# A change to a kernel

A Trainium2 kernel in raw Bass. Each change is traced through the code before it is run; then its result is given, and at the end why.

## The inputs

From the reference program:

~~~python
kernel_name = 'mk_sandwich_d2_jaxref_r8_4a3301'
~~~

The reference program's inputs, by name, type and shape:

~~~text
L0_attn_x: float32 [2, 1024, 128]
L0_attn_Wq: float32 [512, 128]
L0_attn_Wk: float32 [512, 128]
L0_attn_Wv: float32 [1024, 128]
L0_ffn_gate_w: float32 [8, 128]
L0_ffn_w1: float32 [8, 128, 128]
L0_ffn_b1: float32 [8, 128]
L0_ffn_w2: float32 [8, 128, 128]
L0_ffn_b2: float32 [8, 128]
L0_ffn_w3: float32 [8, 128, 128]
L0_ffn_b3: float32 [8, 128]
L0_ffn_sw1: float32 [256, 128]
L0_ffn_sw2: float32 [256, 128]
L0_ffn_sw3: float32 [128, 256]
L1_attn_Wq: float32 [128, 128]
L1_attn_bq: float32 [128]
L1_attn_Wk: float32 [128, 128]
L1_attn_bk: float32 [128]
L1_attn_Wv: float32 [128, 128]
L1_attn_bv: float32 [128]
L1_attn_Wo: float32 [128, 128]
L1_attn_bo: float32 [128]
L1_ffn_wqkv: float32 [2, 128, 1536]
L1_ffn_q_scale: float32 [2, 64]
L1_ffn_k_scale: float32 [2, 64]
L1_ffn_wo: float32 [2, 512, 128]
L1_ffn_ln_g: float32 [2, 128]
L1_ffn_ln_b: float32 [2, 128]
L1_ffn_w1: float32 [2, 128, 682]
L1_ffn_b1: float32 [2, 682]
L1_ffn_w2: float32 [2, 341, 128]
L1_ffn_b2: float32 [2, 128]
~~~

## The kernel

This version passes the check below. Parts that the changes do not touch are left out, as marked.

~~~python
from contextlib import ExitStack
import concourse.bass as bass
from concourse import mybir
F32 = mybir.dt.float32
BF16 = mybir.dt.bfloat16
U32 = mybir.dt.uint32
U16 = mybir.dt.uint16
ALU = mybir.AluOpType
ACT = mybir.ActivationFunctionType
AX_X = mybir.AxisListType.X
P = 128
D = 128
BATCH, SEQ = 2, 1024
TOK = BATCH * SEQ
TILES = TOK // P
# ... lines 16 to 27 left out
DEPTH, H2, HD2, WIN = 2, 8, 64, 64
INNER = H2 * HD2
# ... lines 30 to 90 left out
class Chain:
    def __init__(self, eng, sem, base=0):
        self.eng, self.sem, self.base, self.n = eng, sem, base, 0
    def link(self, ins):
        ins.then_inc(self.sem, 1)
        self.n += 1
    def settle(self):
        self.eng.wait_ge(self.sem, self.base + self.n)
    def step(self, ins):
        self.link(ins)
        self.settle()
def build(nc, a, out):
    with ExitStack() as ctx:
        def sb(name, shape, dt=F32):
            return ctx.enter_context(nc.sbuf_tensor(name, shape, dt))
        def sem(name):
            return ctx.enter_context(nc.semaphore(name))
# ... lines 108 to 111 left out
        ident = sb("ident", [P, P])
# ... lines 113 to 117 left out
        ps = ctx.enter_context(nc.psum_tensor("ps", [P, 8, CH], F32))
# ... lines 119 to 151 left out
        work2 = sb("work2", [P, DEPTH * 3 * INNER])
# ... lines 153 to 201 left out
        half_c = sb("half_c", [P, 2 * H2])
        ident_b = sb("ident_b", [P, P], BF16)
        mask_b = rel[:, :].bitcast(BF16).rearrange("p (t c) -> p t c", c=P)
        rot_c, at = carve(0, TILES, 2, HD2)
        rot_s, at = carve(at, TILES, 2, HD2)
        base_c, at = carve(at, QT, 2, HD2)
        base_s, at = carve(at, QT, 2, HD2)
        mask_f, at = carve(at, 2, P)
        hT, at = carve(at, WIN + TOK)
        l_qkv, at = carve(at, 3 * INNER)
        l_o, at = carve(at, 4, P)
        l_up, at = carve(at, 2 * HID)
        l_down, at = carve(at, 3, P)
        w4up, at = carve(at, DEPTH, 2 * HID)
        w4down, at = carve(at, DEPTH, 3, P)
        qk_scale, at = carve(at, DEPTH, 2, HD2)
        hq, at = carve(at, 2, P)
        hv, at = carve(at, 2, P)
        assert at <= ARENA
        l_b = sb("l_b", [P, 9])
        ss = sb("ss", [P, 2, 2 * H2])
        d_nm = sb("d_nm", [P, 2, H2])
# ... lines 224 to 230 stand in the diff
            .rearrange("p (n m c) -> p n m c", n=2, m=3)
        d_kq = [q_st[:, :], k_st[:, :]]
        d_sq = v_st[:, :, :].rearrange("p a b -> p (a b)").rearrange("p (n c) -> p n c", n=2)
        pf = probsT[:, :, :, :].rearrange("p a k c -> p (a k c)")
        d_p = pf[:, 0:2048].rearrange("p (n h c) -> p n h c", n=2, h=H2)
        d_pT = pf[:, 2048:3072].rearrange("p (h c) -> p h c", h=H2)
        d_kT = pf[:, 3072:4096].rearrange("p (n m c) -> p n m c", n=2, m=4)
        d_qT = pf[:, 4096:4608].rearrange("p (m c) -> p m c", m=4)
# ... lines 239 to 244 stand in the diff
        s_ld_c = sem("s_ld_c")
        s_ld_z = sem("s_ld_z")
        s_out = sem("s_out")
        s_eps = sem("s_eps")
        s_var = sem("s_var")
        s_sd = sem("s_sd")
        s_hvar = sem("s_hvar")
        s_rs = sem("s_rs")
        s_xn = sem("s_xn")
        s_xTp = sem("s_xTp")
        s_xT = sem("s_xT")
        s_yp = sem("s_yp")
        s_dve = sem("s_dve")
        s_yn = sem("s_yn")
        s_res = sem("s_res")
        s_y = [sem(f"s_y{n}") for n in range(4)]
        s_w0p = sem("s_w0p")
        s_w0t = sem("s_w0t")
        s_a_wst = sem("s_a_wst")
        s_a_projq = sem("s_a_projq")
        s_a_projk = sem("s_a_projk")
# ... lines 266 to 342 left out
        s_d_go = sem("s_d_go")
        s_d_wst = sem("s_d_wst")
        s_d_wa = sem("s_d_wa")
        s_d_hq = sem("s_d_hq")
        s_d_hv = sem("s_d_hv")
        s_d_qkp = sem("s_d_qkp")
        s_d_vp = sem("s_d_vp")
        s_d_m = sem("s_d_m")
        s_d_sq = sem("s_d_sq")
        s_d_ss = sem("s_d_ss")
        s_d_cl = sem("s_d_cl")
        s_d_rn = sem("s_d_rn")
        s_d_add = sem("s_d_add")
        s_d_kq = sem("s_d_kq")
        s_d_qkt = sem("s_d_qkt")
        s_d_qT = sem("s_d_qT")
        s_d_kT = sem("s_d_kT")
        s_d_v = sem("s_d_v")
        s_d_vs = sem("s_d_vs")
        s_d_s = sem("s_d_s")
        s_d_nm = sem("s_d_nm")
# ... lines 364 to 370 stand in the diff
        s_d_o = sem("s_d_o")
        s_d_oT = sem("s_d_oT")
        s_d_w = sem("s_d_w")
        s_d_z = sem("s_d_z")
        s_d_chain = sem("s_d_chain")
        s_f_hT = sem("s_f_hT")
        s_f_go = sem("s_f_go")
        s_f_hp = sem("s_f_hp")
        s_f_var = sem("s_f_var")
        s_f_sd = sem("s_f_sd")
        s_f_xn = sem("s_f_xn")
        s_f_xp = sem("s_f_xp")
        s_f_yT = sem("s_f_yT")
        s_f_g = sem("s_f_g")
        s_f_a = sem("s_f_a")
        s_f_ge = sem("s_f_ge")
        s_f_u = sem("s_f_u")
        s_f_y = sem("s_f_y")
        s_f_z = sem("s_f_z")
        s_d_init = sem("s_d_init")
        STACK = 16 * 9
        block = ctx.enter_context(nc.Block())
        @block.sync
        def _(sp):
# ... lines 395 to 397 left out
            sp.dma_start(ident[:, :], a["c_ident"]).then_inc(s_ld_w0, 16)
# ... lines 399 to 426 left out
            def c_stack(s):
# ... lines 428 to 433 left out
                for part, times in enumerate((3, 3, 2)):
# ... lines 435 to 437 left out
                    sp.dma_start(c_q2[buf][r:r + HD1 * times, :, :].rearrange("p j n -> p (j n)"),
                                 q.unsqueeze(0).to_broadcast([times, HD1, 4 * SEQ])).then_inc(s_c_stack[buf], 16)
# ... lines 440 to 485 left out
        def exists(t, shift):
            return not isinstance(t, int) or 0 <= t + shift < TILES
# ... lines 488 to 496 left out
        def _(pe):
            def norm_in(k):
                for g in range(NCH):
                    pe.wait_ge(s_xn, NCH * k + g + 1)
                    for i in range(4):
                        ins = pe.transpose(ps[:, g, i * P:(i + 1) * P], xn[:, 4 * g + i, :], ident[:, :])
                    ins.then_inc(s_xTp, 1)
            def norm_out(k, src=yT):
                for g in range(NCH):
                    for i in range(4):
                        t = 4 * g + i
                        ins = pe.transpose(ps[:, g, i * P:(i + 1) * P], src[:, t * P:(t + 1) * P], ident[:, :])
                    ins.then_inc(s_yp, 1)
            pe.wait_ge(s_ld_w0, 16 * 4)
            for g in range(4):
                for i in range(4):
                    ins = pe.transpose(ps[:, 4 + g, i * P:(i + 1) * P], wnat[:, 4 * g + i, :], ident[:, :])
# ... lines 514 to 516 left out
            for g in range(9):
# ... lines 518 to 521 left out
                if g == 8:
                    ins = pe.transpose(ps[:, 4, 0:STRIP], gnat[:, :], ident[0:STRIP, 0:STRIP])
                else:
                    for i in range(min(4, 30 - 4 * g)):
                        ins = pe.transpose(ps[:, 4 + g % 4, i * P:(i + 1) * P], fnat[:, 4 * g + i, :], ident[:, :])
# ... lines 527 to 567 left out
            with pe.Fori(0, PAIRS) as p:
                for b in range(BATCH):
# ... lines 570 to 586 left out
                    def turn(u):
                        pe.wait_ge(s_a_norm, n0 + u + 1)
                        for half, free in ((0, s_a_evA), (1, s_a_evB)):
                            pe.wait_ge(free, NU + n0 + u + 1)
                            for i in range(4):
                                kt = 4 * half + i
                                ins = pe.transpose(ps[:, 4 + half, i * P:(i + 1) * P],
                                                   probs[:, u % NPB, kt * P:(kt + 1) * P], ident[:, :])
                            ins.then_inc(s_a_trans, 1)
                    for i in range(QT):
# ... lines 597 to 602 left out
                        elif i == 1:
# ... lines 604 to 606 left out
                        elif i == 2:
# ... lines 608 to 690 left out
            def half_out(b):
# ... lines 692 to 696 left out
                for g in range(HALF):
                    for i in range(4):
                        t = QT * b + 4 * g + i
                        ins = pe.transpose(ps[:, 5 + g, i * P:(i + 1) * P], yT[:, t * P:(t + 1) * P], ident[:, :])
                    ins.then_inc(s_yp, 1)
            def half_in(b):
                for g in range(HALF):
# ... lines 704 to 706 left out
                    for i in range(4):
                        ins = pe.transpose(ps[:, 5 + g, i * P:(i + 1) * P], xn[:, QT * b + 4 * g + i, :], ident[:, :])
# ... lines 709 to 736 left out
            for g in range(NCH):
                if g >= 2:
                    pe.wait_ge(s_gT, g - 1)
                for i in range(4):
                    ins = pe.transpose(ps[0:STRIP, 6 + g % 2, i * P:(i + 1) * P], G[:, 4 * g + i, :], ident[:, :])
# ... lines 742 to 796 left out
            def c_turn_max(s):
                pe.wait_ge(s_c_max, UNITS * (s + 1))
                pe.transpose(ps[0:STRIP, 3, 0:P], cmax[:, s % 2, :], ident[:, :]).then_inc(s_c_maxT, 1)
# ... lines 800 to 833 left out
            def c_turn_out(s):
                pe.wait_ge(s_c_o, 2 * (s + 1))
                for qt in range(QT):
                    ins = pe.transpose(ps[:, 6 + qt // 4, (qt % 4) * P:(qt % 4 + 1) * P],
                                       c_o[:, qt * P:(qt + 1) * P], ident[:, :])
                ins.then_inc(s_c_back, 1)
            def c_join(c):
# ... lines 841 to 844 left out
                for i in range(4):
                    ins = pe.transpose(ps[:, c % 2, i * P:(i + 1) * P], c_on[:, 4 * c + i, :], ident[:, :])
# ... lines 847 to 889 left out
            with pe.Fori(0, DEPTH) as l:
                T0 = TILES * l
                def proj_qk(t, par):
                    n = T0 + t
                    pe.wait_ge(s_d_hq, n + 1)
                    if exists(t, -1):
                        pe.wait_ge(s_d_m, n)
                        pe.wait_ge(s_d_sq, n)
                    for i in range(2):
                        ins = pe.matmul(ps[:, i, :], hq[:, par, :], l_qkv[:, i * INNER:(i + 1) * INNER],
                                        start=True, stop=True)
                    ins.then_inc(s_d_qkp, 1)
                def step(t, par):
                    n = T0 + t
                    if exists(t, 0):
                        pe.wait_ge(s_d_kq, n + 1)
                        if exists(t, -2):
                            pe.wait_ge(s_d_pTa, n - 1)
                            pe.wait_ge(s_d_pT, n - 1)
                        for i in range(2 * 4):
                            ins = pe.transpose(ps[:, 4 + i // 4, (i % 4) * P:(i % 4 + 1) * P],
                                               d_kq[par][:, i * P:(i + 1) * P], ident[:, :])
                        ins.then_inc(s_d_qkt, 1)
# ... lines 913 to 919 stand in the diff
                                  start=True, stop=True).then_inc(s_d_vp, 1)
                        pe.wait_ge(s_d_qT, n + 1)
                        pe.wait_ge(s_d_kT, n + 1)
                    if exists(t, 0):
                        if exists(t, -1):
                            pe.wait_ge(s_d_e, n)
                        for i in range(2):
                            pe.matmul(ps[:, 6 + i, :].rearrange("p (h c) -> p h c", c=P), ident_b[:, :],
                                      mask_b[:, bass.ds(t, 1), :].to_broadcast([P, 4, P]),
                                      start=True, stop=False, skip_group_check=True)
                        for h in range(H2):
                            r, m = HD2 * (h % 2), h // 2
                            o = ps[:, 6 + h % 2, m * P:(m + 1) * P]
                            pe.matmul(o[0:WIN, 0:WIN], d_qT[r:r + HD2, m, 0:WIN], d_kT[r:r + HD2, par, m, 0:WIN],
                                      start=False, stop=False, skip_group_check=True)
                            pe.matmul(o[0:WIN, WIN:P], d_qT[r:r + HD2, m, 0:WIN], d_kT[r:r + HD2, 1 - par, m, WIN:P],
                                      start=False, stop=False, skip_group_check=True)
                            ins = pe.matmul(o[WIN:P, :], d_qT[r:r + HD2, m, WIN:P], d_kT[r:r + HD2, par, m, :],
# ... lines 938 to 954 stand in the diff
                        ins.then_inc(s_d_w, 1)
                    if exists(t, 3):
                        proj_qk(t + 3, 1 - par)
                    if exists(t, -1):
                        pe.wait_ge(s_d_pTa, n)
                        pe.wait_ge(s_d_pT, n)
# ... lines 961 to 967 stand in the diff
                                ins = pe.matmul(ps[r:r + HD2, 2, m * P + i * WIN:m * P + (i + 1) * WIN],
                                                v[:, 1 - par, h * HD2:(h + 1) * HD2],
# ... lines 970 to 975 stand in the diff
                proj_qk(1, 1)
                proj_qk(2, 0)
                walk(pe, step, TILES + 2)
                pe.wait_ge(s_f_hT, l + 1)
                for g in range(NCH):
                    for i in range(4):
                        t = 4 * g + i
                        ins = pe.transpose(ps[:, g, i * P:(i + 1) * P], hT[:, WIN + t * P:WIN + (t + 1) * P],
                                           ident[:, :])
                    ins.then_inc(s_f_hp, 1)
                for g in range(NCH):
                    pe.wait_ge(s_f_xn, NCH * l + g + 1)
                    for i in range(4):
                        ins = pe.transpose(ps[:, 4 + g, i * P:(i + 1) * P], xn[:, 4 * g + i, :], ident[:, :])
                    ins.then_inc(s_f_xp, 1)
                def down(c):
                    for m, (r, n) in enumerate(M1):
                        pe.wait_ge(s_f_u, 3 * NCH * l + 3 * c + m + 1)
                        if m == 0 and c >= 2:
                            pe.wait_ge(s_f_z, NCH * l + c - 1)
                        ins = pe.matmul(ps[:, 6 + c % 2, :], l_down[0:n, m, :], gbuf[0:n, c % 2, m, :],
# ... lines 997 to 1016 left out
        def _(dve):
            ch = Chain(dve, s_dve)
            def normalise_stats(n, src):
                for t in range(TILES):
                    ch.link(dve.bn_stats(stats[:, t, :], src(t)))
                ch.settle()
# ... lines 1023 to 1026 left out
                ch.step(dve.reciprocal(rstd[:, :], sd[:, :]))
            def norm_in(k):
# ... lines 1029 to 1033 left out
                for t in range(TILES):
                    ins = dve.tensor_scalar(xn[:, t, :], x_sb[:, t, :], mv[:, t, 0:1], rstd[:, t:t + 1],
                                            ALU.subtract, ALU.mult)
                    if t % 4 == 3:
                        ins.then_inc(s_xn, 1)
            def norm_out(k):
# ... lines 1040 to 1044 left out
                for t in range(TILES):
                    ins = dve.tensor_scalar(xn[:, t, :], ps[:, t // 4, (t % 4) * P:(t % 4 + 1) * P],
                                            mv[:, t, 0:1], rstd[:, t:t + 1], ALU.subtract, ALU.mult)
# ... lines 1048 to 1051 left out
            dve.sem_inc(s_a_evB, NU + 1)
            dve.sem_inc(s_a_oadd, 1)
            dve.wait_ge(s_ld_x, 16 * BATCH)
            norm_in(0)
            for g, dst in enumerate((w0q[:, 0:4, :], w0k[:, 0:4, :], w0v[:, 0:2, :], w0v[:, 2:4, :])):
                dve.wait_ge(s_w0p, g + 1)
                ch.link(dve.tensor_copy(dst, ps[:, 4 + g, :].rearrange("p (n c) -> p n c", n=dst.shape[1])))
            ch.settle()
# ... lines 1060 to 1062 left out
            for g in range(9):
# ... lines 1064 to 1069 left out
                elif g < 8:
# ... lines 1071 to 1089 left out
            def add_out(n, b, qc):
# ... lines 1091 to 1093 left out
                dve.tensor_tensor(y, ps[:, 6 + qc, :], y, ALU.add).then_inc(s_a_oadd, 1)
# ... lines 1095 to 1097 left out
            with dve.Fori(0, PAIRS) as p:
                for b in range(BATCH):
# ... lines 1100 to 1106 left out
                    def rrecip(u):
                        dve.wait_ge(s_a_exp, n0 + u + 1)
                        dve.reciprocal(rrow[:, u:u + 1], rowsum[:, u:u + 1]).then_inc(s_a_rrow, 1)
                        dve.wait_ge(s_a_rrow, n0 + u + 1)
                        dve.tensor_scalar(probs[:, u % NPB, :], probs[:, u % NPB, :], rrow[:, u:u + 1], None,
                                          ALU.mult).then_inc(s_a_norm, 1)
# ... lines 1113 to 1138 left out
            dve.sem_inc(s_y[0], 1)
# ... lines 1140 to 1142 left out
            def per_token(v):
                return v.unsqueeze(2).to_broadcast([P, TILES, E0])
            dve.wait_ge(s_logits, 1)
            ch.step(dve.tensor_reduce(gmax[:, :], lg, AX_X, ALU.max))
            dve.tensor_tensor(gw[:, 0], lg, per_token(gmax[:, :]), ALU.subtract).then_inc(s_gshift, 1)
            dve.wait_ge(s_gexp, 1)
            ch.step(dve.tensor_reduce(gsum[:, :], gw[:, 1], AX_X, ALU.add))
            ch.step(dve.reciprocal(gmax[:, :], gsum[:, :]))
            ch.step(dve.tensor_tensor(gw[:, 2], gw[:, 1], per_token(gmax[:, :]), ALU.mult))
            for t in range(TILES):
                ch.link(dve.max(gw[:, 3, t, :], gw[:, 2, t, :]))
            ch.settle()
            for t in range(TILES):
                ch.link(dve.max_index(top_i[:, t, :], gw[:, 3, t, :], gw[:, 2, t, :]))
            ch.settle()
            ch.step(dve.tensor_copy(gw[:, 4], top_i[:, :, :]))
            for r in range(2):
                ch.link(dve.tensor_tensor(gw[:, 5 + r], iota8[:, :, :], per_token(gw[:, 4, :, r]), ALU.is_equal))
            ch.settle()
            ch.step(dve.tensor_tensor(G[:, :, 24:32], gw[:, 5], gw[:, 6], ALU.add))
            gb = e_sg[:, 0, 0:3 * TILES * E0 // 2].bitcast(BF16).rearrange("p (n t e) -> p n t e", t=TILES, e=E0)
            rest = gw[:, 2]
            for r in range(3):
                ch.step(dve.tensor_copy(gb[:, r], rest))
                ch.step(dve.tensor_copy(G[:, :, 8 * r:8 * r + 8], gb[:, r]))
                if r < 2:
                    ch.step(dve.tensor_tensor(gw[:, 5 + r], rest, gb[:, r], ALU.subtract))
                    rest = gw[:, 5 + r]
            dve.sem_inc(s_G, 1)
            def shared(k):
                dve.wait_ge(s_sh_u, k + 1)
                dve.wait_ge(s_sh_silu, k + 1)
                dve.tensor_tensor(e_sh[:, k % 2, :], ps[:, 2 + k % 2, :], e_sg[:, k % 2, :], ALU.mult)\
                   .then_inc(s_sh_h, 1)
            def scale(k):
# ... lines 1178 to 1181 left out
                dve.tensor_tensor(e_xs[:, k % 2, :], ps[:, 0, :], xT[:, c * CH:(c + 1) * CH], ALU.mult)\
                   .then_inc(s_e_xs, 1)
            def product(k):
# ... lines 1185 to 1188 left out
                dve.scalar_tensor_tensor(out=e_t[:, k % 2, :], in0=ps[:, 4, :], scalar=fb[:, e, 1:2],
                                         in1=e_t3[:, k % 2, :], op0=ALU.add, op1=ALU.mult).then_inc(s_e_t, 1)
            def units(k0, k1, piece):
                for k in range(k0, k1):
# ... lines 1193 to 1199 left out
                    dve.scalar_tensor_tensor(out=e_t3[:, k % 2, :], in0=ps[:, 3, :], scalar=fb[:, e, 2:3],
                                             in1=e_mask[:, k % 2, :], op0=ALU.add, op1=ALU.mult).then_inc(s_e_t3, 1)
# ... lines 1202 to 1204 left out
            def half_stats(b, g, src, wait):
                for i in range(4):
                    if i == 0:
                        dve.wait_ge(*wait)
                    ch.link(dve.bn_stats(stats[:, QT * b + 4 * g + i, :], src(g, i)))
            def half_aggr(b):
                ch.settle()
# ... lines 1212 to 1220 left out
            def half_norm(b, g):
                dve.wait_ge(s_rs, 2 * (2 * b + 1))
                for i in range(4):
                    t = QT * b + 4 * g + i
                    ins = dve.tensor_scalar(xn[:, t, :], turned_y(g, i), mv[:, t, 0:1], rstd[:, t:t + 1],
                                            ALU.subtract, ALU.mult)
# ... lines 1227 to 1230 left out
            dve.tensor_tensor(bias_y[:, :], ps[:, 5, 0:1], b3o[:, :], ALU.add).then_inc(s_c_by, 1)
            dve.tensor_copy(ident_b[:, :], ident[:, :]).then_inc(s_c_by, 1)
# ... lines 1233 to 1245 left out
            def half_xn(b, g):
                dve.wait_ge(s_rs, 2 * (2 * b + 2))
                for i in range(4):
                    t = QT * b + 4 * g + i
                    ins = dve.tensor_scalar(xn[:, t, :], x_sb[:, t, :], mv[:, t, 0:1], rstd[:, t:t + 1],
                                            ALU.subtract, ALU.mult)
# ... lines 1252 to 1268 left out
            def c_max(u):
# ... lines 1270 to 1278 left out
                dve.tensor_tensor_reduce(c_dump[u % 2][:, 0:w], s2, rel[:, SEQ - w:SEQ], 1.0, -3.0e38,
                                         ALU.add, ALU.max, cmax[:, s % 2, m:m + 1]).then_inc(s_c_max, 1)
            def c_divide(s):
                g, b = s % GROUPS, s // GROUPS
                o = ps[:, 6:8, :].rearrange("p n (t j e) -> p (n t) j e", j=4, e=STRIP)
                dve.wait_ge(s_c_back, s + 1)
                dve.reciprocal(c_l[:, :, :], o[:, :, :, HD1]).then_inc(s_c_on, 1)
                dve.wait_ge(s_c_on, 2 * s + 1)
                dve.tensor_tensor(c_on[:, b * QT:(b + 1) * QT, 4 * HD1 * g:4 * HD1 * (g + 1)]
                                  .rearrange("p t (j e) -> p t j e", j=4), o[:, :, :, 0:HD1],
                                  c_l[:, :, :].unsqueeze(3).to_broadcast([P, QT, 4, HD1]), ALU.mult)\
                   .then_inc(s_c_on, 1)
            for u in range(UNITS * SEQS):
                c_max(u)
                if u == 1:
                    in_stats(1, 0)
                if u == 3:
                    in_stats(1, 1)
                    half_aggr(1)
                for s in range(SEQS - 2):
                    if DONE[u - 1] <= NPARTS * (s + 1) + 5 < DONE[u]:
                        c_divide(s)
            c_divide(SEQS - 2)
            c_divide(SEQS - 1)
            norm_out(2)
            norm_in(3)
# ... lines 1305 to 1310 stand in the diff
            for b in range(BATCH):
                ch.link(dve.tensor_copy(mask_b[:, b * QT, :], mask_f[:, 0, :]))
            ch.settle()
# ... lines 1314 to 1319 stand in the diff
                T0 = TILES * l
                lch = Chain(dve, s_d_chain, PER_LAYER * l)
                def shift():
                    lch.link(dve.tensor_copy(hT[0:64, WIN:WIN + TOK], xT[0:64, :]))
                    for b in range(BATCH):
                        lch.link(dve.tensor_copy(hT[64:P, WIN + b * SEQ + 1:WIN + (b + 1) * SEQ],
                                                 xT[64:P, b * SEQ:(b + 1) * SEQ - 1]))
                    lch.settle()
                dve.sem_inc(s_d_layer, 1)
                lch.link(dve.tensor_copy(l_b[:, :], b4[:, l, :]))
                shift()
                dve.sem_inc(s_d_wst, 1)
                dve.tensor_scalar(hq[:, 0, :], hT[:, WIN:WIN + P], 0.0, None, ALU.add).then_inc(s_d_hq, 1)
                dve.tensor_scalar(hq[:, 1, :], hT[:, WIN + P:WIN + 2 * P], 0.0, None, ALU.add).then_inc(s_d_hq, 1)
                sc = qk_scale[:, l, :, :]
                for b in range(BATCH):
                    t0 = b * QT
                    for n in range(2):
                        lch.link(dve.tensor_tensor(rot_c[:, t0:t0 + QT, n, :], base_c[:, :, n, :],
                                                   sc[:, n:n + 1, :].to_broadcast([P, QT, HD2]), ALU.mult))
                        for half in range(2):
                            d, e = 32 * half, 32 * (1 - half)
                            lch.link(dve.tensor_tensor(rot_s[:, t0:t0 + QT, n, d:d + 32], base_s[:, :, n, d:d + 32],
                                                       sc[:, n:n + 1, e:e + 32].to_broadcast([P, QT, 32]), ALU.mult))
                lch.settle()
                def copy_hq(t, par):
                    if exists(t, -2):
                        dve.wait_ge(s_d_qkp, T0 + t - 1)
                    dve.tensor_scalar(hq[:, par, :], hT[:, bass.ds(WIN + t * P, P)], 0.0, None, ALU.add)\
                       .then_inc(s_d_hq, 1)
                def copy_hv(t, par):
                    if exists(t, -2):
                        dve.wait_ge(s_d_vp, T0 + t - 1)
                    dve.tensor_scalar(hv[:, par, :], hT[:, bass.ds(WIN + t * P, P)], 0.0, None, ALU.add)\
                       .then_inc(s_d_hv, 1)
                def rotate(t, par):
                    n = T0 + t
                    qk = ps[:, 0:2, :].rearrange("p n (h d) -> p n h d", d=HD2)
                    mA = d_mA[:, par, :].rearrange("p (n h d) -> p n h d", n=2, d=HD2)
                    mB = d_mB[:, par, :].rearrange("p (n h d) -> p n h d", n=2, d=HD2)
                    def heads(v):
                        return v.rearrange("p t n d -> p n t d").to_broadcast([P, 2, H2, v.shape[3]])
                    dve.wait_ge(s_d_sq, n + 1)
                    if exists(t, -2):
                        dve.wait_ge(s_d_add, n - 1)
                    dve.tensor_tensor(mA, qk, heads(rot_c[:, bass.ds(t, 1), :, :]), ALU.mult)
                    for d, e in ((0, 32), (32, 0)):
                        ins = dve.tensor_tensor(mB[:, :, :, d:d + 32], qk[:, :, :, e:e + 32],
                                                heads(rot_s[:, bass.ds(t, 1), :, d:d + 32]), ALU.mult)
                    ins.then_inc(s_d_m, 1)
                def norms(t, par):
                    n = T0 + t
                    dve.tensor_reduce(ss[:, par, :], d_sq[:, par, :].rearrange("p (h d) -> p h d", d=HD2),
                                      AX_X, ALU.add).then_inc(s_d_ss, 1)
                    dve.wait_ge(s_d_ss, n + 1)
# ... lines 1375 to 1391 stand in the diff
                                          AX_X, ALU.max).then_inc(s_d_nm, 1)
                        dve.wait_ge(s_d_nm, n + 1)
                        dve.scalar_tensor_tensor(out=d_nm8[:, par, :].rearrange("p (c m) -> p c m", c=2),
                                                 in0=d_nm[:, par, :].rearrange("p (c m) -> p c m", c=2), scalar=-1.0,
# ... lines 1396 to 1417 stand in the diff
                copy_hv(0, 0)
                rotate(1, 1)
                norms(1, 1)
                copy_hq(3, 1)
                walk(dve, step, TILES + 2)
                dve.wait_ge(s_d_z, T0 + TILES + 1)
                shift()
                dve.sem_inc(s_f_hT, 1)
                for t in range(TILES):
                    if t % 4 == 0:
                        dve.wait_ge(s_f_hp, NCH * l + t // 4 + 1)
                    lch.link(dve.bn_stats(stats[:, t, :], ps[:, t // 4, (t % 4) * P:(t % 4 + 1) * P]))
                lch.settle()
                dve.sem_inc(s_f_go, 1)
                for t in range(TILES):
                    ins = dve.bn_aggr(mv[:, t, :], stats[:, t, :])
                ins.then_inc(s_f_var, 1)
                dve.wait_ge(s_f_sd, l + 1)
                lch.step(dve.reciprocal(rstd[:, :], sd[:, :]))
                for t in range(TILES):
                    ins = dve.tensor_scalar(xn[:, t, :], ps[:, t // 4, (t % 4) * P:(t % 4 + 1) * P],
                                            mv[:, t, 0:1], rstd[:, t:t + 1], ALU.subtract, ALU.mult)
                    if t % 4 == 3:
                        ins.then_inc(s_f_xn, 1)
                def add_down(c):
                    dve.wait_ge(s_f_y, NCH * l + c + 1)
                    z = xT[:, c * CH:(c + 1) * CH]
                    dve.scalar_tensor_tensor(out=z, in0=ps[:, 6 + c % 2, :], scalar=l_b[:, 6:7], in1=z,
                                             op0=ALU.add, op1=ALU.add).then_inc(s_f_z, 1)
                for c in range(NCH):
                    for m, (r, n) in enumerate(M1):
# ... lines 1449 to 1451 left out
                        dve.scalar_tensor_tensor(out=gbuf[0:n, c % 2, m, :], in0=ps[0:n, 3 + m, :],
                                                 scalar=l_b[0:n, m:m + 1], in1=gbuf[0:n, c % 2, m, :],
                                                 op0=ALU.add, op1=ALU.mult).then_inc(s_f_u, 1)
# ... lines 1455 to 1461 left out
        def _(act):
            def norm_in(k):
                act.wait_ge(s_var, (1, 3, 0, 5)[k])
                act.activation(sd[:, :], mv[:, :, 1], ACT.Sqrt, bias=eps_c[:, 0:1]).then_inc(s_sd, 1)
                for g in range(NCH):
                    act.wait_ge(s_xTp, NCH * k + g + 1)
                    act.copy(xT[:, g * CH:(g + 1) * CH], ps[:, g, :]).then_inc(s_xT, 1)
# ... lines 1469 to 1471 left out
            act.sem_inc(s_a_evA, NU + 1)
            act.wait_ge(s_eps, 1)
            norm_in(0)
            def a_evac_q(m):
                act.wait_ge(s_a_projq, m)
                act.copy(q_st[:, :].rearrange("p (n c) -> p n c", n=2), ps[:, 0:2, :]).then_inc(s_a_q, 1)
            def a_evac_v(m, b):
                act.wait_ge(s_a_projv0, m)
                act.copy(a_v[b][:, 0:4, :].rearrange("p (n k) c -> p n (k c)", n=2), ps[:, 0:2, :])\
# ... lines 1481 to 1484 left out
            with act.Fori(0, PAIRS) as p:
                for b in range(BATCH):
# ... lines 1487 to 1495 left out
                    def copy_out(u):
                        act.wait_ge(s_a_trans, 2 * (n0 + u) + 1)
                        c, q = u // 4, (u // 2 % 2) * P
                        act.copy(a_pT[:, c % 2, u % 2, 0:4, q:q + P],
# ... lines 1500 to 1523 left out
            def shared_out(c):
                act.wait_ge(s_sh_z, c + 1)
                act.copy(yT[:, c * CH:(c + 1) * CH], ps[:, 4, :]).then_inc(s_sh_y, 1)
            def mask(k):
# ... lines 1528 to 1530 left out
                act.copy(e_mask[:, k % 2, :], ps[:, 1, :]).then_inc(s_e_mask, 1)
# ... lines 1532 to 1541 left out
            def half_in(b, g):
                n = NCH * 2 + HALF * b + g
                act.wait_ge(s_xTp, n + 1)
                act.copy(xT[:, b * SEQ + g * CH:b * SEQ + (g + 1) * CH], ps[:, 5 + g, :]).then_inc(s_xT, 1)
# ... lines 1546 to 1550 left out
            def c_part0(b, w):
                act.wait_ge(s_c_fl, 4 * b + 2 * w + 2)
                act.copy(c_part[b][:, w, 0, :], c_fl[b][w]).then_inc(s_c_p0, 1)
            def c_part1(b, w):
                act.wait_ge(s_c_r1, 2 * b + w + 1)
                act.copy(c_part[b][:, w, 1, :], c_fl[b][w]).then_inc(s_c_p1, 1)
            def c_value(b, g):
                act.wait_ge(s_c_projv, 2 * b + g + 1)
                act.copy(v_nat[:, QT * b + 4 * g:QT * b + 4 * g + 4, :].rearrange("p k c -> p (k c)"), ps[:, 5 + g, :])\
# ... lines 1560 to 1565 left out
            for g in range(NCH):
                act.wait_ge(s_gTp, g + 1)
                act.copy(gT[:, g * CH:(g + 1) * CH], ps[0:STRIP, 6 + g % 2, :]).then_inc(s_gT, 1)
# ... lines 1569 to 1622 left out
            def c_out(s):
                if s >= 1:
                    act.wait_ge(s_c_back, s)
                for bank in range(2):
                    act.wait_ge(s_c_pv, QT * s + 4 * bank + 4)
                    act.copy(c_o[:, bank * CH:(bank + 1) * CH], ps[:, 6 + bank, :]).then_inc(s_c_o, 1)
            def c_join(c):
                act.wait_ge(s_c_onT, c + 1)
                act.copy(c_oT[:, c * CH:(c + 1) * CH], ps[:, c % 2, :]).then_inc(s_c_oT, 1)
# ... lines 1632 to 1637 left out
                for c in range(DONE[u], DONE[u + 1]):
                    c_soft(c)
                    if c >= NPARTS and c % NPARTS == 3:
                        c_out(c // NPARTS - 1)
                    if c == NPARTS * (SEQS - 1) + 20:
                        c_join(0)
                        c_join(1)
            c_out(SEQS - 1)
            c_join(2)
            c_join(3)
            act.wait_ge(s_c_yc, NCH)
            act.sem_inc(s_y[2], 1)
            norm_out(2)
            norm_in(3)
            with act.Fori(0, DEPTH) as l:
                T0 = TILES * l
                def square(t, par):
                    if exists(t, -2):
                        act.wait_ge(s_d_ss, T0 + t - 1)
                    act.wait_ge(s_d_qkp, T0 + t + 1)
                    act.activation(d_sq[:, par, :], ps[:, 0:2, :].rearrange("p n c -> p (n c)"), ACT.Square)\
# ... lines 1659 to 1673 stand in the diff
                            act.wait_ge(s_d_vs, n)
                        act.copy(d_va[:, par, :], ps[:, 3, :])
                        act.copy(d_vs[0:WIN, par, :], ps[0:WIN, 3, :]).then_inc(s_d_v, 1)
                    if exists(t, -1):
                        act.wait_ge(s_d_pt, n)
                        act.copy(d_pT[:, 0:4, :].rearrange("p h c -> p (h c)"), ps[:, 4, :]).then_inc(s_d_pTa, 1)
                    if exists(t, 0):
                        act.wait_ge(s_d_nm8, n + 1)
                        for h in range(H2):
                            hd = 2 * (h % 4) + h // 4
                            ins = act.activation(d_p[:, par, h, :], ps[:, 6 + h // 4, (h % 4) * P:(h % 4 + 1) * P],
                                                 ACT.Exp, bias=d_nm8[:, par, h:h + 1],
                                                 scale=d_rn[:, par, hd:hd + 1],
                                                 accum_out=d_sum[:, par, h:h + 1])
                        ins.then_inc(s_d_e, 1)
                    if exists(t, 3):
                        square(t + 3, 1 - par)
                act.wait_ge(s_d_layer, l + 1)
                act.sem_inc(s_d_go, 1)
                act.copy(l_qkv, w4qkv[:, l, :])
                act.copy(l_up, w4up[:, l, :])
                for m, (r, n) in enumerate(M1):
                    act.copy(l_down[0:n, m, :], w4down[0:n, l, m, :])
                act.copy(l_o, w4o[:, l, :, :]).then_inc(s_d_wa, 1)
# ... lines 1698 to 1717 left out
        def _(pool):
# ... lines 1719 to 1722 left out
            def norm_out(k):
                for g in range(NCH):
                    x = x_sb[:, 4 * g:4 * g + 4, :]
                    pool.wait_ge(s_yn, NCH * k + g + 1)
                    pool.tensor_tensor(x, x, xn[:, 4 * g:4 * g + 4, :], ALU.add).then_inc(s_res, 1)
# ... lines 1728 to 1737 left out
            pool.tensor_scalar(b3s[:, :], b3n[:, 0:1], HD1 ** -0.5, None, ALU.mult).then_inc(s_c_w, 1)
# ... lines 1739 to 1744 left out
            pool.sem_inc(s_e_y, 2)
# ... lines 1746 to 1749 left out
            def gather(k):
# ... lines 1751 to 1756 left out
                pool.tensor_tensor(y, y, e_t[:, k % 2, :], ALU.add).then_inc(s_e_y, 1)
            def half_rstd(b, n):
                half = slice(QT * b, QT * (b + 1))
                pool.wait_ge(s_hvar, 2 * b + n)
                pool.tensor_scalar(rstd[:, half], mv[:, half, 1], EPS, None, ALU.add).then_inc(s_rs, 1)
                pool.wait_ge(s_rs, 2 * (2 * b + n) - 1)
                pool.tensor_tensor(rstd[:, half], rstd[:, half], half_c[:, 0:QT], ALU.pow).then_inc(s_rs, 1)
            def half_res(b, g):
# ... lines 1765 to 1767 left out
                pool.tensor_tensor(x, x, xn[:, t:t + 4, :], ALU.add).then_inc(s_res, 1)
            def half_xn(b, g):
                if g == 0:
                    pool.wait_ge(s_rs, 2 * (2 * b + 2))
                for i in range(4):
                    t = QT * b + 4 * g + i
                    ins = pool.tensor_scalar(xn[:, t, :], x_sb[:, t, :], mv[:, t, 0:1], rstd[:, t:t + 1],
                                             ALU.subtract, ALU.mult)
# ... lines 1776 to 1819 left out
            def c_split(s):
                pool.wait_ge(s_c_neg, s + 1)
                if s >= 1:
                    pool.wait_ge(s_c_mout, 16 * s)
                pool.tensor_copy(c_np[:, 0, :], c_nm[:, :]).then_inc(s_c_split, 1)
                pool.wait_ge(s_c_split, 4 * s + 1)
                pool.tensor_tensor(c_nm[:, :], c_nm[:, :], c_np[:, 0, :], ALU.subtract).then_inc(s_c_split, 1)
                pool.wait_ge(s_c_split, 4 * s + 2)
                pool.tensor_copy(c_np[:, 1, :], c_nm[:, :]).then_inc(s_c_split, 1)
                pool.wait_ge(s_c_split, 4 * s + 3)
                pool.tensor_tensor(c_np[:, 2, :], c_nm[:, :], c_np[:, 1, :], ALU.subtract).then_inc(s_c_split, 1)
            for s in range(SEQS):
                c_split(s)
                if 2 <= s + 1 < SEQS:
                    pool.wait_ge(s_c_pv, QT * s)
                    c_values(s + 1)
            norm_out(2)
            pool.wait_ge(s_d_init, 1)
            with pool.Fori(0, DEPTH) as l:
                T0 = TILES * l
                def unit_norm(t, par):
# ... lines 1841 to 1846 stand in the diff
                    pool.wait_ge(s_d_add, n + 1)
                    pool.wait_ge(s_d_rn, n + 1)
                    v = kq[:, INNER:2 * INNER].rearrange("p (h d) -> p h d", d=HD2)
# ... lines 1850 to 1860 stand in the diff
                unit_norm(1, 1)
                walk(pool, step, TILES)
            norm_out(3)
def _constants():
    import numpy as np
    f = np.float32
    c = {"c_ident": np.eye(128, dtype=f)}
    e, part, r = np.meshgrid(np.arange(E0), np.arange(2), np.arange(STRIP), indexing="ij")
    pick = np.where(part == 0, (r < 24) & (r % 8 == e), r == 24 + e).astype(f)
    c["c_sel"] = np.ascontiguousarray(np.broadcast_to(pick.transpose(2, 0, 1)[..., None], (STRIP, E0, 2, P)))
    c["c_iota8"] = np.ascontiguousarray(np.broadcast_to(np.arange(E0, dtype=f), (P, TILES, E0)))
    p, k = np.arange(P)[:, None], np.arange(SEQ)[None, :] - (SEQ - P)
    c["c_rel"] = np.where(k <= p, 0.0, -1e32).astype(f)
    def bits(x):
        u = np.ascontiguousarray(x, dtype=f).view(np.uint32)
        return ((u + 0x7FFF + ((u >> 16) & 1)) >> 16).astype(np.uint16)
    def value(u):
        return (u.astype(np.uint32) << 16).view(f)
    far = np.zeros((2, FAR + 3, H1, SEQ), dtype=f)
    rest = np.power(f(2.0 ** (-8.0 / H1)), np.arange(1, H1 + 1, dtype=f)).astype(f)
    at = np.arange(SEQ)
    for part in range(3):
# ... lines 1883 to 1893 left out
    half = np.arange(0, HD2, 2, dtype=f)
    pos = np.arange(SEQ, dtype=f)
    angle = pos[:, None] * (f(1.0) / np.power(f(10000.0), half / f(HD2)))[None, :]
    base = (half + f(0.4 * HD2)) / f(1.4 * HD2)
    scale = np.power(base[None, :], ((pos - SEQ // 2) / f(WIN // 2))[:, None])
# ... lines 1899 to 1903 left out
    seen = (q % WIN <= k) & (k <= q % WIN + WIN)
    first = seen & ~((q < WIN) & (k < WIN))
    swap = lambda m: np.where(q < WIN, np.roll(m, WIN, axis=1), m)
# ... lines 1907 to 1957 left out
~~~

## The check

Each version is built for the chip and then run in the instruction-level simulator with its race detector on. The run must end, and the outputs must be finite and agree with the reference within bounds. A version can fail by a data race, a semaphore race, a deadlock, NaN or inf, wrong values, a read of memory that it has not written, or a refusal by the build. The simulator fills memory that was never written with NaN and refuses most reads of bytes that still belong to an earlier tile.

## Change 1, to the kernel above

~~~diff
--- before.py
+++ after.py
@@ -224,7 +224,8 @@
         d_nm8 = sb("d_nm8", [P, 2, H2])
         d_rn = sb("d_rn", [P, 2, 2 * H2])
         d_sum = sb("d_sum", [P, 2, H2])
-        d_rr = sb("d_rr", [P, 2, H2])
+        d_rr = sb("d_rr", [P, INNER])
+        ones_c = sb("ones_c", [P, 1])
         d_mA = probs[:, 0:2, :]
         d_mB = probs[:, 2:4, :]
         gbuf = probs[:, :, :].rearrange("p n c -> p (n c)")[:, 0:2 * 3 * CH]\
@@ -239,6 +240,7 @@
         d_o = pf[:, 4608:5632].rearrange("p (n m c) -> p n m c", n=2, m=4)
         d_va = pf[:, 5632:6656].rearrange("p (n c) -> p n c", n=2)
         d_vs = pf[:, 6656:7680].rearrange("p (n c) -> p n c", n=2)
+        d_R = pf[:, 7680:8192]
         s_ld_x = sem("s_ld_x")
         s_ld_w0 = sem("s_ld_w0")
         s_ld_f = sem("s_ld_f")
@@ -364,7 +366,8 @@
         s_d_nm8 = sem("s_d_nm8")
         s_d_e = sem("s_d_e")
         s_d_rr = sem("s_d_rr")
-        s_d_p = sem("s_d_p")
+        s_d_R = sem("s_d_R")
+        s_d_Rc = sem("s_d_Rc")
         s_d_pt = sem("s_d_pt")
         s_d_pT = sem("s_d_pT")
         s_d_pTa = sem("s_d_pTa")
@@ -913,7 +916,7 @@
                     if exists(t, 0):
                         pe.wait_ge(s_d_hv, n + 1)
                         if exists(t, -2):
-                            pe.wait_ge(s_d_z, n - 1)
+                            pe.wait_ge(s_d_Rc, n - 1)
                         if exists(t, -1):
                             pe.wait_ge(s_d_v, n)
                         pe.matmul(ps[:, 3, :], hv[:, par, :], l_qkv[:, 2 * INNER:3 * INNER],
@@ -938,17 +941,15 @@
                                             start=False, stop=True, skip_group_check=True)
                         ins.then_inc(s_d_s, 1)
                     if exists(t, -1):
-                        pe.wait_ge(s_d_p, n)
+                        pe.wait_ge(s_d_e, n)
                         for h in range(H2):
                             ins = pe.transpose(ps[:, 4 + h // 4, (h % 4) * P:(h % 4 + 1) * P],
                                                d_p[:, 1 - par, h, :], ident[:, :])
                         ins.then_inc(s_d_pt, 1)
                     if exists(t, -2):
-                        pe.wait_ge(s_d_oT, n - 1)
+                        pe.wait_ge(s_d_oT, n)
                         if exists(t, 0):
                             pe.wait_ge(s_d_v, n + 1)
-                        elif t == TILES + 1:
-                            pe.wait_ge(s_d_z, n - 1)
                         for m in range(4):
                             ins = pe.matmul(ps[:, 3, 0:P], l_o[:, m, :], d_o[:, par, m, :],
                                             start=(m == 0), stop=(m == 3))
@@ -961,7 +962,7 @@
                         pe.wait_ge(s_d_vs, n)
                         pe.wait_ge(s_d_v, n)
                         if exists(t, -2):
-                            pe.wait_ge(s_d_oT, n - 1)
+                            pe.wait_ge(s_d_oT, n)
                         for h in range(H2):
                             r, m = HD2 * (h % 2), h // 2
                             for i, v in enumerate((d_vs, d_va)):
@@ -970,6 +971,15 @@
                                                 d_pT[:, 4 * (h % 2) + m, i * WIN:(i + 1) * WIN], start=True, stop=True,
                                                 skip_group_check=True)
                         ins.then_inc(s_d_o, 1)
+                    if exists(t, -1):
+                        pe.wait_ge(s_d_rr, n)
+                        if exists(t, 0):
+                            pe.wait_ge(s_d_v, n + 1)
+                        if exists(t, -2):
+                            pe.wait_ge(s_d_z, n)
+                        for m in range(4):
+                            ins = pe.transpose(ps[:, 3, m * P:(m + 1) * P], d_rr[:, m * P:(m + 1) * P], ident[:, :])
+                        ins.then_inc(s_d_R, 1)
                 pe.wait_ge(s_d_wa, l + 1)
                 pe.wait_ge(s_d_wst, l + 1)
                 proj_qk(0, 0)
@@ -1305,6 +1315,7 @@
             ch.link(dve.memset(hT[:, :], 0.0))
             ch.link(dve.memset(d_vs[:, 0, :], 0.0))
             ch.link(dve.memset(d_kT[:, :, :, :], 0.0))
+            ch.link(dve.memset(ones_c[:, :], 1.0))
             dve.wait_ge(s_ld_r, 16 * 3)
             ch.link(dve.tensor_copy(mask_b, mask_f[:, 1:2, :].to_broadcast([P, TILES, P])))
             ch.settle()
@@ -1314,6 +1325,7 @@
             dve.wait_ge(s_ld_d, 16 * 31)
             dve.wait_ge(s_xT, NCH * 4)
             dve.sem_inc(s_d_z, 1)
+            dve.sem_inc(s_d_oT, 1)
             dve.sem_inc(s_d_init, 1)
             PER_LAYER = 36
             with dve.Fori(0, DEPTH) as l:
@@ -1375,17 +1387,13 @@
                     dve.tensor_scalar(ss[:, par, :], ss[:, par, :], 1e-24, None, ALU.max).then_inc(s_d_cl, 1)
                 def step(t, par):
                     n = T0 + t
-                    if exists(t, 0):
-                        if exists(t, -1):
-                            dve.wait_ge(s_d_v, n)
-                            if exists(t, -2):
-                                dve.wait_ge(s_d_o, n - 1)
-                            dve.tensor_scalar(d_vs[WIN:P, par, :], d_va[WIN:P, 1 - par, :], 0.0, None, ALU.add)\
-                               .then_inc(s_d_vs, 1)
-                        else:
-                            dve.sem_inc(s_d_vs, 1)
                     if exists(t, 2):
                         rotate(t + 2, par)
+                    if exists(t, -2):
+                        dve.wait_ge(s_d_o, n - 1)
+                        dve.wait_ge(s_d_Rc, n - 1)
+                        dve.tensor_tensor(d_o[:, par, :, :].rearrange("p m c -> p (m c)"), ps[:, 2, :], d_R,
+                                          ALU.mult).then_inc(s_d_oT, 1)
                     if exists(t, 0):
                         dve.wait_ge(s_d_s, n + 1)
                         dve.tensor_reduce(d_nm[:, par, :], ps[:, 6:8, :].rearrange("p n (h c) -> p (n h) c", c=P),
@@ -1396,22 +1404,25 @@
                                                  in1=d_rn[:, par, 0:H2].rearrange("p (m c) -> p c m", c=2),
                                                  op0=ALU.mult, op1=ALU.mult).then_inc(s_d_nm8, 1)
                     if exists(t, -1):
+                        dve.wait_ge(s_d_e, n)
+                        if exists(t, -2):
+                            dve.wait_ge(s_d_R, n - 1)
+                        dve.reciprocal(d_rr[:, :].rearrange("p (m c d) -> p c m d", m=4, c=2),
+                                       d_sum[:, 1 - par, :].rearrange("p (c m) -> p c m", c=2).unsqueeze(3)
+                                       .to_broadcast([P, 2, 4, HD2])).then_inc(s_d_rr, 1)
                         dve.wait_ge(s_d_pt, n)
                         dve.tensor_copy(d_pT[:, 4:8, :].rearrange("p h c -> p (h c)"), ps[:, 5, :])\
                            .then_inc(s_d_pT, 1)
-                    if exists(t, 2):
-                        norms(t + 2, par)
                     if exists(t, -2):
                         dve.wait_ge(s_d_w, n - 1)
                         z = xT[:, bass.ds((t - 2) * P, P)]
                         dve.tensor_tensor(z, ps[:, 3, 0:P], z, ALU.add).then_inc(s_d_z, 1)
+                    if exists(t, 2):
+                        norms(t + 2, par)
                     if exists(t, 4):
                         copy_hq(t + 4, par)
                     if exists(t, 1):
                         copy_hv(t + 1, 1 - par)
-                    if exists(t, 0):
-                        dve.wait_ge(s_d_e, n + 1)
-                        dve.reciprocal(d_rr[:, par, :], d_sum[:, par, :]).then_inc(s_d_rr, 1)
                 rotate(0, 0)
                 norms(0, 0)
                 copy_hq(2, 0)
@@ -1659,15 +1670,16 @@
                        .then_inc(s_d_sq, 1)
                 def step(t, par):
                     n = T0 + t
+                    if exists(t, -2):
+                        act.wait_ge(s_d_R, n - 1)
+                        if exists(t, -3):
+                            act.wait_ge(s_d_oT, n - 1)
+                        act.copy(d_R, ps[:, 3, :]).then_inc(s_d_Rc, 1)
                     if exists(t, 0):
                         act.wait_ge(s_d_qkt, n + 1)
                         act.copy(d_qT, ps[:, 4, :].rearrange("p (m c) -> p m c", m=4)).then_inc(s_d_qT, 1)
                         act.copy(d_kT[:, par, :, :], ps[:, 5, :].rearrange("p (m c) -> p m c", m=4))\
                            .then_inc(s_d_kT, 1)
-                    if exists(t, -2):
-                        act.wait_ge(s_d_o, n - 1)
-                        act.copy(d_o[:, par, :, :], ps[:, 2, :].rearrange("p (m c) -> p m c", m=4))\
-                           .then_inc(s_d_oT, 1)
                     if exists(t, 0):
                         act.wait_ge(s_d_vp, n + 1)
                         if exists(t, -1):
@@ -1841,6 +1853,8 @@
                     n = T0 + t
                     kq = d_kq[par]
                     pool.wait_ge(s_d_m, n + 1)
+                    if exists(t, -2):
+                        pool.wait_ge(s_d_qkt, n - 1)
                     pool.tensor_tensor(kq, d_mA[:, par, :], d_mB[:, par, :], ALU.add).then_inc(s_d_add, 1)
                     pool.wait_ge(s_d_cl, n + 1)
                     pool.tensor_tensor(d_rn[:, par, :], ss[:, par, :], half_c[:, :], ALU.pow).then_inc(s_d_rn, 1)
@@ -1850,11 +1864,16 @@
                     pool.tensor_tensor(v, v, d_rn[:, par, H2:2 * H2].unsqueeze(2).to_broadcast([P, H2, HD2]), ALU.mult)\
                         .then_inc(s_d_kq, 1)
                 def step(t, par):
-                    if exists(t, 0):
-                        v = d_p[:, par, :, :]
-                        pool.wait_ge(s_d_rr, T0 + t + 1)
-                        pool.tensor_tensor(v, v, d_rr[:, par, :].unsqueeze(2).to_broadcast([P, H2, P]), ALU.mult)\
-                            .then_inc(s_d_p, 1)
+                    n = T0 + t
+                    if exists(t, -1):
+                        pool.wait_ge(s_d_v, n)
+                        if exists(t, -2):
+                            pool.wait_ge(s_d_o, n - 1)
+                        v = d_va[WIN:P, 1 - par, :]
+                        pool.tensor_tensor(d_vs[WIN:P, par, :], v, ones_c[WIN:P, 0:1].to_broadcast([P - WIN, INNER]),
+                                           ALU.mult).then_inc(s_d_vs, 1)
+                    else:
+                        pool.sem_inc(s_d_vs, 1)
                     if exists(t, 2):
                         unit_norm(t + 2, par)
                 unit_norm(0, 0)
~~~

### Trace

1. The hunks, in order.
- `d_rr` grows from `[P, 2, H2]` to `[P, INNER]`, single slot; `ones_c [P, 1]` is new. This adds under 2 KiB per partition.
- `d_R = pf[:, 7680:8192]` is new, after `d_vs`.
- `s_d_p` goes; `s_d_R` and `s_d_Rc` come.
- PE, V projection: the bank 3 wait becomes `s_d_Rc, n - 1`.
- PE, transposes of P wait on `s_d_e, n`; the W and PV matmuls wait on `s_d_oT, n`; the `s_d_z` wait for the last trip goes.
- PE, new: four transposes of `d_rr` into bank 3, increment `s_d_R`.
- DVE init: memset of `ones_c`, one increment of `s_d_oT`.
- DVE step: the `d_vs` copy leaves; the `d_o` multiply enters; the reciprocal moves to tile t-1 and writes 512 columns; `norms` moves after the z add.
- ACT step: the `d_o` copy leaves; the `d_R` copy enters.
- Pool `unit_norm`: new wait on `s_d_qkt`. Pool step: the probability scaling and its `s_d_rr` wait leave; the `d_vs` copy enters.

2. Does the seeded `s_d_oT` agree with its waits? The seed is 1, and DVE adds one at t = 2..17. After step t the value is 1 + T0 + (t-1) = n. PE waits for `n` before W and PV at step t, meaning tile t-2. At l=1, t=2 the value needed is 18 = 1 + 16 + 1. ACT waits for `n - 1` before overwriting `d_R`, meaning step t-1. If `walk` treats t=2 as symbolic, `n - 1` = T0+1 is already met. The counts agree.

3. Does bank 3 stay ordered? At t=5, l=0: ACT copies R of tile 3 (`s_d_R` ≥ 4) and sets `s_d_Rc` = 4. PE waits for 4, then projects V of tile 5; ACT copies it and sets `s_d_v` = 6. PE waits for 6 and `s_d_oT` ≥ 5, then writes W; DVE adds z and `s_d_z` = 1+4 = 5. PE waits `s_d_z, n` = 5 and writes R of tile 4. At t=1 there is no z to wait for, and `s_d_v` ≥ 2 covers the bank. At t=16 and 17, `s_d_oT, n` implies that the R copy finished, since the DVE multiply waited on `s_d_Rc, n - 1`. Closed by those waits.

4. Is the factor laid out correctly? `d_rr` column is m·128 + c·64 + d, and `d_sum` is indexed (c m), matching `hd = 2 * (h % 4) + h // 4`. Transposing block m places head 2m+c on partitions 64c..64c+63, tokens along columns. PV writes `r = HD2 * (h % 2)`, block m, in bank 2. The layouts agree, so the unnormalised product times R is the right value. The output has three free dims. PSUM is only one input of the multiply, as the Trainium skill's PSUM page requires ("at most one tensor input from PSUM").

5. The `d_rr` and `d_R` slots. DVE waits `s_d_R, n - 1` before rewriting `d_rr`; PE waits `s_d_rr, n`, and `s_d_rr` reaches T0+t at step t. ACT waits `s_d_oT, n - 1` before rewriting `d_R`. Both close. The declared length of `probsT` is on a line left out, so the bound 8192 is not confirmed here.

6. The moved `d_vs` copy. Pool at step t reads `d_va[WIN:P, 1 - par]` after `s_d_v, n`, and writes `d_vs[WIN:P, par]` after `s_d_o, n - 1`, which is PV of tile t-2, the last reader of that slot. Both inputs and the output start at partition 64 in SBUF. `ones_c` is written before `ch.settle()` and `s_d_init`, for which Pool waits. `s_d_vs` becomes T0+t+1 per step, as the ACT wait `n` and PE wait `n` expect. ACT lost `s_d_o, n - 1` before overwriting `d_va[:, par]`; it now waits on `s_d_R, n - 1`, incremented by transposes issued after that PV, and matmuls complete in program order per the Trainium skill's TensorE page. Closed.

7. Can the step cycle? At step t: ACT's R copy needs PE step t-1 and DVE step t-1. PE then projects V, ACT copies, DVE multiplies after Rc, PE makes scores, DVE makes `nm8`, the reciprocal uses exp of t-1, PE transposes and makes W, DVE adds z. `norms(t+2)` uses the square of t+2 from ACT step t-1. Pool's new wait for tile t+2 is `s_d_qkt` ≥ n+1, the transpose at PE step t, which needs nothing from Pool step t. No cycle.

8. What went with the removed Pool wait `s_d_rr, T0 + t + 1`? The old reciprocal ran after `dve.wait_ge(s_d_e, n + 1)`, so Pool began `unit_norm(t + 2, par)` only after the exponentials of tile t. The new `s_d_qkt` wait restores the order for `d_kq[par]`. `unit_norm` also writes `d_rn[:, par, :]`: `pool.tensor_tensor(d_rn[:, par, :], ss[:, par, :], half_c[:, :], ALU.pow)`. The slot has two entries, and tile t+2 takes the same entry as tile t. Who still reads it? DVE's `nm8` of tile t, and ACT's eight activations with `scale=d_rn[:, par, hd:hd + 1]`.

9. Is the write ordered after those reads? For t=4, l=0, Pool writes `d_rn[:, 0]` for tile 6 after: `s_d_v` ≥ 4 (ACT step 3), `s_d_o` ≥ 3 (PE step 3), `s_d_m` ≥ 7 (rotate(6), early in DVE step 4), `s_d_qkt` ≥ 5 (early in PE step 4), `s_d_cl` ≥ 7 (norms(6), DVE step 4). Before `norms(6)` DVE waited on `s_d_s` ≥ 5, `s_d_e` ≥ 4, `s_d_pt` ≥ 4 and `s_d_w` ≥ 3. The `s_d_e` value 4 is tile 3. PE's W at step 4 waits on `s_d_oT` ≥ 4 and `s_d_v` ≥ 5; ACT's V copy precedes its exponentials of tile 4. `square(6)` belongs to ACT step 3. No chain contains `s_d_e` ≥ 5.

10. Could another read close it? The `nm8` read precedes `norms(6)` on DVE, so that one is ordered. The ACT reads start only after the same `nm8`, as `act.wait_ge(s_d_nm8, n + 1)` says, and eight activations follow, while DVE goes on to reciprocal, pT copy, z and norms, and Pool to the pow. The two branches fork at `nm8` and do not meet before the Pool write. The first conflict is already at t=0: `unit_norm(2, 0)` against the exponentials of tile 0. `d_sum`, `d_nm8` and `d_p` close, because DVE step t+1 waits on `s_d_e` and ACT waits on `s_d_pt`.

11. Weighing. Counts, layout, banks and progress hold. The missing order between Pool's pow into `d_rn[:, par]` and ACT's scale reads of tile t is present on every trip with a tile t+2, and the race detector should report it. Wrong values could follow from the same overlap but would be met later. The forecast is a data race on `d_rn`.

Verdict before the run: it fails with a data race (chance of passing: 7 in 100).

### Result

The version failed with a data race.

~~~text
RaceCondition: Single-core race (core 0)
WRITE(d_rn) without proper synchronization with prior op READ(d_rn) which is Activation instruction #747, but this WRITE is only synchronized with Activation instructions through #744.
Prior Instruction I-9340 : ACT Activation wait:S[s_d_nm8]>=R[Activation_tmp_9320] out=[dt.float32@probsT_set:[[8192, 128], [1, 128]], dt.float32@d_sum_set:[[16, 128], [1, 1]]] in=[dt.float32@ps_set+3072:[[4096, 128], [1, 128]], dt.float32@d_nm8_set:[[16, 128], [1, 1]], dt.float32@d_rn_set:[[32, 128], [1, 1]], 0] func=ActivationFunctionType.Exp 
Current Instruction I-9996 :  PL TensorTensor wait:S[s_d_cl]>=R[Pool_tmp_9990] out=[dt.float32@d_rn_set:[[32, 128], [1, 16]]] in=[dt.float32@ss_set:[[32, 128], [1, 16]], dt.float32@half_c_set:[[16, 128], [1, 16]]] op=AluOpType.pow  update:S[s_d_rn]++1
~~~

## Trying a fix

Steps 8 to 10 of the trace found this fault. I-9996 is Pool's `ALU.pow` write of `d_rn[:, par, :]`; ACT #747, I-9340, is an `ACT.Exp` reading it as scale. Pool is ordered only through ACT #744. The pow must wait for tile t-2's exponentials.

~~~diff
--- before.py
+++ after.py
@@ -1858,4 +1858,6 @@
                     pool.tensor_tensor(kq, d_mA[:, par, :], d_mB[:, par, :], ALU.add).then_inc(s_d_add, 1)
                     pool.wait_ge(s_d_cl, n + 1)
+                    if exists(t, -2):
+                        pool.wait_ge(s_d_e, n - 1)
                     pool.tensor_tensor(d_rn[:, par, :], ss[:, par, :], half_c[:, :], ALU.pow).then_inc(s_d_rn, 1)
                     pool.wait_ge(s_d_add, n + 1)
~~~

In `unit_norm(t, par)` the slot's previous reader is tile t-2, whose last exponential brings `s_d_e` to T0 + t - 1, exactly `n - 1`. Tiles 0 and 1 need no such wait within a layer. The exponentials of t-2 use factors Pool has already made, so no cycle forms. The `d_va`, `d_vs`, `d_R` and `d_rr` slots recount as closed, and the message's row length of 8192 confirms the `probsT` bound. A hidden fault on left-out lines remains the risk. Chance of passing: 86 in 100.

The patched version failed with a data race.

~~~text
RaceCondition: Serialization hazard (Pool instruction with Q7 core 4 reading SBUF partitions 64-79 then Pool instruction with Q7 core 0 reading SBUF partitions 64-79): the earlier instruction is Pool instruction #146 and engine Pool is only synchronized with Pool instructions through #145 when the current instruction issues; two Q7 cores both reading, or both writing, the same 16 SBUF partitions at the same time can corrupt data and hang the Pool engine (seen on trn2 hardware). Make the Pool engine wait for the earlier instruction's completion before it issues the current one.
Earlier instruction:
I-10000 :  PL TensorTensor wait:S[s_d_rn]>=R[Pool_tmp_9990] out=[dt.float32@q_st_set+512:[[1024, 128], [1, 512]]] in=[dt.float32@q_st_set+512:[[1024, 128], [1, 512]], dt.float32@d_rn_set+8:[[32, 128], [1, 8], [0, 64]]] op=AluOpType.mult  update:S[s_d_kq]++1
Current instruction:
[cut]
~~~

### A second try, on top of the first

The `d_rn` race is gone and a fault it hid shows. Pool #146, I-10000, is `unit_norm`'s final multiply, which increments `s_d_kq`. It starts at partition 0, so core 4 reads 64-79. The current instruction is cut; it is likely the moved `d_vs` copy, whose operands start at `WIN`, so core 0 reads 64-79. Waits on `s_d_v` and `s_d_o` do not cover that multiply. The slip also exists in reverse: the next `unit_norm` add starts at partition 0, with nothing awaiting the copy. Both directions need a Pool completion wait. Before step t's copy, `unit_norm` has run through tile t+1, so `s_d_kq` owes `n + 2`, while tile t+1 exists; the last step follows only another copy. After the copy, `s_d_vs` owes `n + 1`. This keeps the copy on Pool.

~~~diff
--- before.py
+++ after.py
@@ -1869,4 +1869,6 @@
                     n = T0 + t
                     if exists(t, -1):
+                        if exists(t, 1):
+                            pool.wait_ge(s_d_kq, n + 2)
                         pool.wait_ge(s_d_v, n)
                         if exists(t, -2):
@@ -1875,4 +1877,5 @@
                         pool.tensor_tensor(d_vs[WIN:P, par, :], v, ones_c[WIN:P, 0:1].to_broadcast([P - WIN, INNER]),
                                            ALU.mult).then_inc(s_d_vs, 1)
+                        pool.wait_ge(s_d_vs, n + 1)
                     else:
                         pool.sem_inc(s_d_vs, 1)
~~~

Both waits name increments of Pool instructions already issued, so they add no cycle. At t=1, `s_d_kq` reaches T0 + 3 after `unit_norm(2, 0)`; at t=14 it reaches T0 + 16, the layer's total. The wait after the copy also covers the last step, the next layer and `norm_out(3)`. A value too high would show as a deadlock, but the counts agree. A third fault, hidden behind this one, is the remaining risk. Chance of passing: 85 in 100.

The patched version passed the check.

The run confirms the waits together; neither `s_d_kq` nor `s_d_vs` was tested alone, and the patched version was not run on a chip. It cures both faults and gives up overlap: Pool's pow now follows tile t-2's exponentials, and the copy no longer overlaps its Pool neighbours. The wait on `s_d_vs` at t=14 precedes just another copy, so it is spare. The second message cuts the current instruction; that it is the `d_vs` copy is inferred from its core 0 at partitions 64-79 and borne out by the pass. The counts of both tries take `walk`, which is on lines left out, to call `step` once for each tile in order.

## Why change 1 failed

A write needs a semaphore path from every earlier read of the same bytes on another engine; the first message and the code both rest on this. In the passing kernel DVE waited on `s_d_e, n + 1` before the reciprocal, and Pool on `s_d_rr, T0 + t + 1` before `unit_norm(t + 2, par)`, which ordered the two.

The second rule comes from the second message: two Pool instructions in which different Q7 cores read, or write, the same 16 partitions need a completion wait or an explicit drain of Pool between them. The cores are counted from the operand's start partition. In the passing kernel DVE made the `d_vs` copy, and the printed Pool instructions of the step covered all partitions from 0, so no such shift arose there.

A chip is exposed too: engines are ordered only by semaphores, and an early pow changes the scale. How often is not run.

The trace in hindsight. The forecast was right. Steps 8 to 10 decided it: the deleted `s_d_rr` wait, the shared two-entry slot, and no chain holding `s_d_e` ≥ 5 at t=4. Recounted: `s_d_oT` is n after step t, bank 3 at t=5 gives 4, 6, 5, 5, and growth is 1988 bytes. Step 6 closed the `d_vs` copy on waits and never asked about its start at partition 64 beside Pool neighbours starting at 0; once the first race was gone, the run of the first try failed on a shift of Q7 cores, and the patched version adds `s_d_kq` and `s_d_vs` waits there. Step 5 left the length of `probsT` to an unprinted line; the first message gives its row as 8192 elements, so `d_R` fits.

To carry over. When a removed operation carried a wait, list every buffer that the following instructions of that engine overwrite, and check that each earlier reader on another engine still has a semaphore path to the write. When an operation moves to Pool, compare its start partition with those of its Pool neighbours, before and after.
